# A change to a kernel

A Trainium2 kernel in raw Bass. Each change is traced through the code before it is run; then its result is given, and at the end why.

## The inputs

From the reference program:

~~~python
kernel_name = 'mk_flamingo_gated_d1_seqx_r4_1c35ac'
~~~

The reference program's inputs, by name, type and shape:

~~~text
x: float32 [32, 128, 512]
ctx_2048: float32 [32, 128, 512]
g_xattn: float32 [1]
g_ffn: float32 [1]
L0_xattn_Wq: float32 [512, 128]
L0_xattn_Wkv: float32 [1024, 128]
L0_xattn_Wout: float32 [128, 512]
L0_xattn_bout: float32 [128]
L0_ffn_w_gate: float32 [2048, 512]
L0_ffn_w_up: float32 [2048, 512]
L0_ffn_w_down: float32 [512, 2048]
~~~

## The kernel

This version passes the check below. Parts that the changes do not touch are left out, as marked.

~~~python
import concourse.bass as bass
from concourse import mybir
from contextlib import ExitStack
F32 = mybir.dt.float32
F16 = mybir.dt.float16
BF16 = mybir.dt.bfloat16
F8 = mybir.dt.float8e4
ALU = mybir.AluOpType
ACT = mybir.ActivationFunctionType
AX = mybir.AxisListType
def gated_cross_attention_and_bitlinear_ffn(
    nc, x, ctx, g_xattn, g_ffn, WqT, WkvT, WoutT, bout, w_gateT, w_upT, w_downT, hadamard, eye, y
):
    B, C, N = x.shape
    HID = WqT.shape[1]
    D = 64
    H = HID // D
    NP = H // 2
    NT = N // 128
    FF = w_gateT.shape[1]
    FC = FF // 128
    FS = FF // 512
    LN_EPS = 1e-5
    Q_EPS = 1e-5
    MAGIC = 1536.0
    EXP_SHIFT = 8.0
    cm = ExitStack()
    with cm:
        def sb(name, shape, dt):
            return cm.enter_context(nc.sbuf_tensor(name, shape, dt))
        def pb(name, shape, dt):
            return cm.enter_context(nc.psum_tensor(name, shape, dt))
        def sem(name):
            return cm.enter_context(nc.semaphore(name))
        eye32 = sb("eye32", [128, 128], F32)
        eye16 = sb("eye16", [128, 128], F16)
# ... lines 37 to 68 left out
        neg_max = sb("neg_max", [128, H, NT], F16)
        max_row = sb("max_row", [4 * NT, 2, 128], F16)
# ... lines 71 to 74 left out
        P = sb("P", [128, 2, 2 * N], F32)
        P_hl = sb("P_hl", [128, 2, 2, NT, N], F16)
        rsum = sb("rsum", [128, NT], F32)
        O = sb("O", [128, NT, HID], F32)
        OT = sb("OT", [128, 2, NP, N], F16)
# ... lines 80 to 86 left out
        xq = sb("xq", [128, N], F16)
        xqT = sb("xqT", [128, NT, 128], BF16)
        cs = sb("cs", [128, 8 + FS], F32)
        th = sb("th", [128, 2, 512], F32)
        hb = sb("hb", [128, 2, FF], F32)
        hT = sb("hT", [128, 2, FF], F16)
        hq = hb[:, 0, 0:FF // 2].bitcast(F16)
        hqT = hT[:, 0, :].bitcast(BF16).rearrange("p (a t) -> p a t", a=FC)
        yo = z[:, 1, :]
        A_BANKS, S_BANKS = 2, 2
        psA = pb("psA", [128, A_BANKS, 512], F32)
        psS = pb("psS", [128, S_BANKS, 512], F32)
        psO = pb("psO", [128, 2, 512], F32)
        psC = pb("psC", [128, 2, 512], F32)
        consts_in, attn_w_in = sem("consts_in"), sem("attn_w_in")
        had_copied = sem("had_copied")
        attn_w_split = sem("attn_w_split")
        raw_in = [sem("raw_in_0"), sem("raw_in_1"), sem("raw_in_2")]
        raw_summed, raw_rounded, abs_done = sem("raw_summed"), sem("raw_rounded"), sem("abs_done")
        w_chain = sem("w_chain")
        w_rowsum, w_sum = sem("w_rowsum"), sem("w_sum")
        ones_done, tb_done, tanh_done, w_ready, half_done = sem("ones_done"), sem("tb_done"), sem("tanh_done"), sem("w_ready"), sem("half_done")
        x_in, ctx_in, out_done = sem("x_in"), sem("ctx_in"), sem("out_done")
        a_chain = sem("a_chain")
        a_var, a_rstd = sem("a_var"), sem("a_rstd")
        a_hi, a_lo = sem("a_hi"), sem("a_lo")
        a_filled = sem("a_filled")
        a_split_hi = sem("a_split_hi")
        a_free = sem("a_free")
        heads_in, max_in = [sem("heads_in_0"), sem("heads_in_1")], [sem("max_in_0"), sem("max_in_1")]
        s_filled = sem("s_filled")
        p_done = sem("p_done")
        p_hi, p_lo = sem("p_hi"), sem("p_lo")
        p_used = sem("p_used")
        o_filled = sem("o_filled")
        o_rsum = sem("o_rsum")
        o_hi = sem("o_hi")
        o_free = sem("o_free")
# ... lines 125 to 139 left out
        A_ORDER = [("q", 0), ("k", 0)]
        for p in range(NP):
            between = {1: [("v", p)], 3: [("q", p + 1)], 5: [("k", p + 1)]} if p < NP - 1 else {1: [("v", p)]}
            for i in range(2 * NT):
                A_ORDER += [("max", 2 * NT * p + i)] + between.get(i, [])
            if p == NP // 2:
                A_ORDER.insert(len(A_ORDER) - 7, ("row", 0))
        A_ORDER += [("row", 1)]
        A_USES = len(A_ORDER)
        S_USES = H * NT
        HALF = H * NT // 2
        O_ORDER = []
        for h in range(H):
            O_ORDER.append(("pv", h))
            if h % 2 == 0 and h:
                O_ORDER.append(("oT", h // 2 - 1))
        O_USES = len(O_ORDER)
        C_ORDER = [("oT", NP - 1), ("out", 0), ("zT", 0), ("had", 0), ("xqT", 0)]
        for s in range(FS):
# ... lines 159 to 163 left out
        C_USES = len(C_ORDER)
        SCALAR_FREES = ("had", "had2")
        C_FREES_A = sum(name in SCALAR_FREES for name, _ in C_ORDER)
        C_FREES_V = C_USES - C_FREES_A - 1
        A_CHAIN, C_CHAIN = 2, 13
        FLY = 4
        def at(eng, s, per, n, k):
            v = n * per + k
            if isinstance(v, int):
                if v > 0:
                    eng.wait_ge(s, v)
                return
            eng.wait_ge(s, v)
        def before(u, uses, banks=2):
            return (0, u - banks) if u >= banks else (-1, max(v for v in range(uses) if v % banks == u % banks))
        def o_use(name, i):
            return O_ORDER.index((name, i))
        def c_use(name, i):
            return C_ORDER.index((name, i))
        def c_free_count(u):
            if u == C_USES - 1:
                return y_done, 1, 1
            mine = C_ORDER[u][0] in SCALAR_FREES
            count = sum((name in SCALAR_FREES) == mine for name, _ in C_ORDER[:u + 1])
            return (c_free_a, C_FREES_A, count) if mine else (c_free_v, C_FREES_V, count)
        def a_use(name, i):
            return A_ORDER.index((name, i))
        LAST_PROJECTION = max(u for u, (name, _) in enumerate(A_ORDER) if name in "qkv")
        def max_head(i):
            return 2 * (i // (2 * NT)) + i % 2
        def max_tile(i):
            return i // 2 % NT
        LOADS = [(m, piece) for m in range(3) for piece in (0, 1, 2, 3, 0)]
        W_STEPS = [("w_load", 0), ("w_load", 1), ("w_load", 2)]
        for m in range(3):
            i = 5 * m
            W_STEPS += [("w_abs", i), ("w_load", i + 3), ("w_abs", i + 1), ("w_abs", i + 2), ("w_abs", i + 3),
# ... lines 201 to 204 left out
        TICKS = H * NT
        PV_LAG = 5
        PLAN = [[] for _ in range(TICKS)]
# ... lines 208 to 211 left out
            PLAN[k].append((offset, "b_pv", (j // NT, j % NT)))
            if j % NT == NT - 1 and j // NT % 2 == 0 and j // NT:
                PLAN[k].append((offset, "b_oT", j // NT // 2 - 1))
        PLAN[PV_LAG + 3].append((0, "b_xb", 0))
        PLAN[0].append((0, "a_heads", 1))
        PLAN[1].append((0, "a_maxrow", 1))
        PLAN[PV_LAG + 4].append((2, "a_load", 0))
        for i, (name, j) in enumerate(A_ORDER[:-1]):
            step = {"max": "a_max", "row": "a_maxrow"}.get(name, "a_proj")
            PLAN[2 + i * (TICKS - 2) // (A_USES - 1)].append((1, step, (name, j) if step == "a_proj" else j))
        PLAN[17].append((1, "a_heads", 0))
        for k in range(TICKS):
            PLAN[k].append((0, "b_p", (k // NT, k % NT)))
        for k, name in ((28, "a_stat"), (29, "a_rstd"), (30, "a_norm"), (31, "a_lo")):
            PLAN[k].append((2, name, 0))
        C_START = PV_LAG
        for k, name, i in ([(0, "b_oT", NP - 1), (2, "b_out", 0), (2, "b_out", 1), (2, "b_out", 2), (2, "b_out", 3), (3, "c_stat", 0), (4, "c_rstd", 0), (4, "c_norm", 0),
                            (5, "c_z", 0), (7, "c_zT", 0), (8, "c_had", 0), (10, "c_xqT", 0)]
                           + [(11, "c_gate", 0), (11, "c_up", 0), (12, "c_gate", 1), (12, "c_up", 1),
# ... lines 231 to 237 left out
        def delayed(names):
            plan = [[x for x in tick if x[1] not in names] for tick in PLAN]
            for k, tick in enumerate(PLAN):
                late = [x for x in tick if x[1] in names]
                if k + 1 == TICKS:
                    late = [(offset - 1, name, i) for offset, name, i in late]
                plan[(k + 1) % TICKS][0:0] = late
            return plan
        def run(eng, steps_of, plan=PLAN):
            def iteration(t, parity, check):
                for k, tick in enumerate(plan):
                    for offset, name, i in tick:
                        if name in steps_of and (not check or 0 <= t + offset < B):
                            steps_of[name](t + offset, (parity + offset) % 2, i)
                    if check and t in (-1, 0):
                        part = (t + 1) * TICKS + k
                        for name, i in W_STEPS[part * len(W_STEPS) // (2 * TICKS):(part + 1) * len(W_STEPS) // (2 * TICKS)]:
                            if name in steps_of:
                                steps_of[name](i)
# ... lines 257 to 263 left out
        def butterfly(s):
            w = 128 << s
            a = hb[:, s % 2, :].rearrange("p (g two w) -> p g two w", two=2, w=w)
            o = hb[:, 1 - s % 2, :].rearrange("p (g two w) -> p g two w", two=2, w=w)
            return a, o
        def butterfly_waits(eng, n, s):
            if s == 0:
                at(eng, c_free_v, C_FREES_V, n, c_free_count(c_use("up", FS - 1))[2])
                at(eng, hq_done, 1, n, 0)
            else:
                at(eng, fly_v, FLY, n, s)
                at(eng, fly_p, FLY, n, s)
        def p_read(eng, n, h, jt):
            if jt < NT - 1:
                at(eng, p_used, H, n, h - 1)
            else:
                off, last = (0, h - 2) if h >= 2 else (-1, H + h - 2)
                at(eng, o_filled, O_USES, n, off * O_USES + o_use("pv", last) + 1)
        def columns_bank(p):
            return psO[:, o_use("oT", p) % 2, :] if p < NP - 1 else psC[:, c_use("oT", p) % 2, :]
        def columns_taken(eng, n, p):
            if p < NP - 1:
                at(eng, o_filled, O_USES, n, o_use("oT", p) + 1)
            else:
                at(eng, c_filled, C_USES, n, c_use("oT", p) + 1)
        def projected(u):
            return sum(name in "qkv" for name, _ in A_ORDER[:u + 1])
        def halves_of(tile, par):
            name, i = tile
            if name == "v":
                return v_hi[:, par, i, :, 0:D], v_lo[:, par, i, :, :]
            part = 0 if name == "q" else 2
            return qk[:, part, i, :], qk[:, part + 1, i, :]
        def shaped_as(dst, bank):
            return bank if len(dst.shape) == 2 else bank.rearrange("p (h d) -> p h d", h=H)
        block = cm.enter_context(nc.Block())
# ... lines 300 to 303 left out
        TERNARY = [(w_gateT, wg_t), (w_upT, wu_t), (w_downT, wd_t)]
        def piece_of(w, m, piece):
            kk = FF // TERNARY[m][1].shape[2]
            return w[:, piece * kk:(piece + 1) * kk, :]
        @block.sync
        def _(sp):
            for dst, src in ((eye32[:], eye), (th[:, 0, 0:128], hadamard),
                             (gates[:, 0:1], g_xattn.unsqueeze(0).to_broadcast([128, 1])),
                             (gates[:, 1:2], g_ffn.unsqueeze(0).to_broadcast([128, 1])),
                             (bo[:, 0:1], bout.unsqueeze(1))):
                sp.dma_start(dst, src).then_inc(consts_in, 16)
            sp.dma_start(attn_raw[:, 0:HID], WqT).then_inc(attn_w_in, 16)
            sp.dma_start(attn_raw[:, HID:3 * HID], WkvT).then_inc(attn_w_in, 16)
            sp.dma_start(attn_raw[:, 3 * HID:3 * HID + NP * C].rearrange("p (a c) -> p a c", a=NP),
                         WoutT.rearrange("(a p) c -> p a c", p=128)).then_inc(attn_w_in, 16)
            def w_load(i):
                m, piece = LOADS[i]
                w, t = TERNARY[m]
                if i >= 3:
                    before_m, j = divmod(i - 3, 5)
                    if j == 0:
                        sp.wait_ge(raw_summed, before_m + 1)
                    else:
                        sp.wait_ge(raw_rounded, 4 * before_m + j)
                sp.dma_start(raw[i % 3].rearrange("p (a f) -> p a f", f=t.shape[2]),
                             piece_of(w.rearrange("(a p) f -> p a f", p=128), m, piece)).then_inc(raw_in[i % 3], 16)
            def a_load(n, par, _):
                at(sp, xb_done, 1, n, -1)
                sp.dma_start(xt[:, par, :], x[n]).then_inc(x_in, 16)
                at(sp, a_lo, 2, n, 0)
                sp.dma_start(ct[:], ctx[n]).then_inc(ctx_in, 16)
            def a_heads(n, par, g):
                at(sp, a_free, A_USES, n, a_use("k", 2 * g + 1) + 1)
                sp.sem_inc(passed, 1)
                at(sp, s_filled, S_USES, n, (g + 1) * HALF - S_USES)
                pairs = slice(g * NP // 2, (g + 1) * NP // 2)
                for odd in range(2):
                    heads = slice(4 * g + odd, 4 * g + odd + 3, 2)
                    own = slice(D * odd, D * odd + D)
                    for part, dst in ((2, k1[0:D, heads, :]), (3, k1[D:2 * D, heads, :]), (0, q1[0:D, heads, :]),
                                      (0, q1[D:2 * D, heads, :]), (2, k2[0:D, heads, :]), (1, q2[0:D, heads, :])):
                        sp.dma_start(dst, qk[own, part, pairs, :]).then_inc(heads_in[g], 16)
            def a_maxrow(n, par, g):
                at(sp, a_free, A_USES, n, a_use("row", g) + 1)
                sp.sem_inc(passed, 1)
                at(sp, s_filled, S_USES, n, (g + 1) * HALF - S_USES)
                sp.dma_start(q2[D:D + 1, 4 * g:4 * g + 4, :], max_row[:, g, :]).then_inc(max_in[g], 16)
            def c_down(n, par, q):
                if q < FS - 1:
                    return
                at(sp, y_done, 1, n, 1)
                sp.dma_start(y[n], yo).then_inc(out_done, 16)
            run(sp, dict(w_load=w_load, a_load=a_load, a_heads=a_heads, a_maxrow=a_maxrow, c_down=c_down))
            sp.wait_ge(out_done, 16 * B)
        @block.gpsimd
        def _(pool):
            G = nc.gpsimd
            G.memset(minus_half[:], -0.5).then_inc(half_done, 1)
            G.memset(ln_eps[:], LN_EPS).then_inc(half_done, 1)
            pool.wait_ge(half_done, 2)
            def a_rstd_(n, par, _):
                at(pool, a_chain, A_CHAIN, n, 2)
                G.tensor_tensor(a_rs[:, 0:1], a_mv[:, 1:2], ln_eps[:], ALU.add).then_inc(a_var, 1)
                at(pool, a_var, 1, n, 1)
                at(pool, a_hi, 3, n, 0)
                G.tensor_tensor(a_rs[:, 1:2], a_rs[:, 0:1], minus_half[:], ALU.pow).then_inc(a_rstd, 1)
            def a_lo_(n, par, _):
                at(pool, a_filled, A_USES, n, LAST_PROJECTION + 1 - A_USES)
                at(pool, a_hi, 3, n, 2)
                G.tensor_tensor(x_hl[:, 1, :], xn[:], x_hl[:, 0, :], ALU.subtract).then_inc(a_lo, 1)
                at(pool, a_hi, 3, n, 3)
                G.tensor_tensor(c_hl[:, 1, :], ct[:], c_hl[:, 0, :], ALU.subtract).then_inc(a_lo, 1)
            def b_xb(n, par, _):
                at(pool, c_free_v, C_FREES_V, n, c_free_count(c_use("out", 0))[2] - C_FREES_V)
                at(pool, x_in, 16, n, 16)
                G.tensor_tensor(xb[:], xt[:, par, :], bo[:, 1:2].to_broadcast([128, N]), ALU.add).then_inc(xb_done, 1)
            def c_rstd_(n, par, _):
                at(pool, c_chain, C_CHAIN, n, 2)
                G.tensor_tensor(c_rs[:, 0:1], c_mv[:, 1:2], ln_eps[:], ALU.add).then_inc(c_var, 1)
                at(pool, c_var, 1, n, 1)
                G.tensor_tensor(c_rs[:, 1:2], c_rs[:, 0:1], minus_half[:], ALU.pow).then_inc(c_rstd, 1)
            def c_z(n, par, _):
                at(pool, c_chain, C_CHAIN, n, 3)
                at(pool, out_done, 16, n, 0)
                for stage in range(2):
                    w = 128 << stage
                    a = z[:, stage, :].rearrange("p (g two w) -> p g two w", two=2, w=w)
                    o = z[:, 1 - stage, :].rearrange("p (g two w) -> p g two w", two=2, w=w)
                    if stage:
                        at(pool, z_chain, 4, n, 2)
                    G.tensor_tensor(o[:, :, 0, :], a[:, :, 0, :], a[:, :, 1, :], ALU.add).then_inc(z_chain, 1)
                    G.tensor_tensor(o[:, :, 1, :], a[:, :, 0, :], a[:, :, 1, :], ALU.subtract).then_inc(z_chain, 1)
            def c_fly(n, par, s):
                butterfly_waits(pool, n, s)
                a, o = butterfly(s)
                G.tensor_tensor(o[:, :, 1, :], a[:, :, 0, :], a[:, :, 1, :], ALU.subtract).then_inc(fly_p, 1)
            def b_p(n, par, hj):
                h, jt = hj
                if jt % 2 == 0:
                    return
                c = (h * NT + jt) // 2
                p_read(pool, n, h, jt)
                at(pool, p_hi, S_USES // 2, n, c + 1)
                part = slice(jt - 1, jt + 1)
                G.tensor_tensor(P_hl[:, h % 2, 1, part, :], P[:, c % 2, :].rearrange("p (t i) -> p t i", t=2),
                                P_hl[:, h % 2, 0, part, :], ALU.subtract).then_inc(p_lo, 1)
            pool.wait_ge(tb_done, 1)
            run(pool, dict(b_p=b_p, a_rstd=a_rstd_, a_lo=a_lo_, b_xb=b_xb, c_rstd=c_rstd_, c_z=c_z, c_fly=c_fly),
                plan=delayed(("b_p",)))
        @block.vector
        def _(dve):
            V = nc.vector
# ... lines 416 to 421 left out
            dve.wait_ge(consts_in, 16 * 5)
            V.tensor_copy(eye16[:], eye32[:]).then_inc(ones_done, 1)
            V.tensor_copy(had16[:], th[:, 0, 0:128]).then_inc(had_copied, 1)
            links = [0]
            def link(ins):
                links[0] += 1
                ins.then_inc(w_chain, 1)
                dve.wait_ge(w_chain, links[0])
# ... lines 430 to 436 left out
            link(V.tensor_tensor(wqkv_lo[:], w_in, wqkv_hi[:], ALU.subtract))
            V.tensor_tensor(wo_lo, wo_in, wo_hi, ALU.subtract).then_inc(attn_w_split, 1)
            dve.wait_ge(tanh_done, 1)
            V.tensor_tensor(bo[:, 1:2], bo[:, 0:1], tg[:, 0:1], ALU.mult).then_inc(tb_done, 1)
            dve.wait_ge(tb_done, 1)
            dve.wait_ge(had_copied, 1)
            def w_scale(m):
                dve.wait_ge(abs_done, 4 * (m + 1))
                V.tensor_reduce(ws[:, 12:13], w_abs_sum[:], AX.X, ALU.add).then_inc(w_rowsum, 1)
                dve.wait_ge(w_sum, m + 1)
                link(V.tensor_scalar(ws[:, m:m + 1], psC[:, 0, 0:1], 1.0 / (N * FF), Q_EPS, ALU.mult, ALU.max))
                link(V.tensor_scalar(ws[:, 4 + m:5 + m], ws[:, m:m + 1], 0.5, None, ALU.mult))
                link(V.tensor_scalar(ws[:, 8 + m:9 + m], ws[:, m:m + 1], -0.5, None, ALU.mult))
            def w_round(i):
                m, piece = LOADS[i]
                t = piece_of(TERNARY[m][1], m, piece).rearrange("p a f -> p (a f)")
                dve.wait_ge(raw_in[i % 3], 16 * (i // 3 + 1))
                link(V.tensor_scalar(w_below, raw[i % 3], ws[:, 8 + m:9 + m], None, ALU.is_lt))
                V.scalar_tensor_tensor(t, raw[i % 3], ws[:, 4 + m:5 + m], w_below, ALU.is_gt,
                                       ALU.subtract, saturate=False).then_inc(raw_rounded, 1)
                dve.wait_ge(raw_rounded, 4 * m + i % 5)
            def w_finish(_):
                link(V.tensor_scalar(ws[:, 4:7], ws[:, 0:3], 1.0 / 127.0, None, ALU.mult))
                V.tensor_tensor(ws[:, 7:8], ws[:, 6:7], tg[:, 1:2], ALU.mult).then_inc(w_ready, 1)
                dve.wait_ge(w_ready, 1)
            def a_stat_(n, par, _):
                at(dve, x_in, 16, n, 16)
                V.bn_stats(a_stat[:], xt[:, par, :]).then_inc(a_chain, 1)
                at(dve, a_chain, A_CHAIN, n, 1)
                V.memset(idle[:], 0.0)
                V.bn_aggr(a_mv[:], a_stat[:]).then_inc(a_chain, 1)
            def a_norm(n, par, _):
                at(dve, a_rstd, 1, n, 1)
                V.tensor_scalar(xn[:], xt[:, par, :], a_mv[:, 0:1], a_rs[:, 1:2], ALU.subtract,
                                ALU.mult).then_inc(a_hi, 1)
                at(dve, a_hi, 3, n, 1)
                at(dve, a_filled, A_USES, n, LAST_PROJECTION + 1 - A_USES)
                V.tensor_copy(x_hl[:, 0, :], xn[:]).then_inc(a_hi, 1)
                at(dve, ctx_in, 16, n, 16)
                V.tensor_copy(c_hl[:, 0, :], ct[:]).then_inc(a_hi, 1)
            def a_proj(n, par, tile):
                u = A_ORDER.index(tile)
                at(dve, a_split_hi, 3 * NT, n, projected(u))
                hi, lo = halves_of(tile, par)
                V.tensor_tensor(lo, shaped_as(lo, psA[:, u % A_BANKS, :]), hi, ALU.subtract).then_inc(a_free, 1)
            def a_max(n, par, i):
                h, it, u = max_head(i), max_tile(i), a_use("max", i)
                if i % HALF == 0:
                    at(dve, a_filled, A_USES, n, a_use("row", i // HALF) + 1 - A_USES)
                at(dve, a_filled, A_USES, n, u + 1)
                V.tensor_reduce(neg_max[:, h, it:it + 1], psA[:, u % A_BANKS, :], AX.X, ALU.max,
                                negate=True).then_inc(a_free, 1)
            def a_maxrow(n, par, g):
                u = a_use("row", g)
                at(dve, a_filled, A_USES, n, u + 1)
                at(dve, max_in[g], 16, n, 0)
                V.tensor_copy(max_row[:, g, :], psA[0:4 * NT, u % A_BANKS, 0:64].bitcast(F16)).then_inc(a_free, 1)
            def b_pv(n, par, hi):
                h, it = hi
                if it != NT - 1:
                    return
                u = o_use("pv", h)
                at(dve, o_filled, O_USES, n, u + 1)
                o = psO[:, u % 2, 0:NT * (D + 1)].rearrange("p (t d) -> p t d", t=NT)
                at(dve, o_free, O_USES, n, u)
                V.reciprocal(rsum[:].unsqueeze(2), o[:, :, D:D + 1]).then_inc(o_rsum, 1)
                at(dve, o_rsum, H, n, h + 1)
                if h % 2 == 0:
                    columns_taken(dve, n - 1, h // 2)
                V.tensor_tensor(O[:, :, h * D:(h + 1) * D], o[:, :, 0:D],
                                rsum[:].unsqueeze(2).to_broadcast([128, NT, D]), ALU.mult).then_inc(o_free, 1)
            def b_oT(n, par, p):
                at(dve, o_hi, NP, n, p + 1)
                V.tensor_tensor(OT[:, 1, p, :], columns_bank(p), OT[:, 0, p, :],
                                ALU.subtract).then_inc(o_free if p < NP - 1 else c_free_v, 1)
            def b_out(n, par, p):
                if p < NP - 1:
                    return
                u = c_use("out", 0)
                at(dve, c_filled, C_USES, n, u + 1)
                at(dve, xb_done, 1, n, 1)
                at(dve, y_done, 1, n, 0)
                V.scalar_tensor_tensor(y1[:], psC[:, u % 2, :], tg[:, 0:1], xb[:], ALU.mult,
                                       ALU.add).then_inc(c_free_v, 1)
            def c_stat_(n, par, _):
                at(dve, c_free_v, C_FREES_V, n, c_free_count(c_use("out", 0))[2])
                V.bn_stats(c_stat[:], y1[:]).then_inc(c_chain, 1)
                at(dve, c_chain, C_CHAIN, n, 1)
                V.memset(idle[:], 0.0)
                V.bn_aggr(c_mv[:], c_stat[:]).then_inc(c_chain, 1)
            def c_norm(n, par, _):
                at(dve, c_rstd, 1, n, 1)
                at(dve, c_filled, C_USES, n, c_use("zT", 0) + 1 - C_USES)
                V.tensor_scalar(z[:, 0, :], y1[:], c_mv[:, 0:1], c_rs[:, 1:2], ALU.subtract,
                                ALU.mult).then_inc(c_chain, 1)
            def c_zT(n, par, _):
                at(dve, c_hi, 1 + FS, n, 1)
                V.tensor_tensor(zT[:, 1, :], psC[:, c_use("zT", 0) % 2, :], zT[:, 0, :],
                                ALU.subtract).then_inc(c_free_v, 1)
            def c_had(n, par, _):
                u = c_use("had", 0)
                at(dve, c_filled, C_USES, n, u + 1)
                V.tensor_reduce(cs[:, 0:1], psC[:, u % 2, :], AX.X, ALU.max,
                                apply_absolute_value=True).then_inc(c_chain, 1)
                at(dve, c_chain, C_CHAIN, n, 4)
                V.tensor_scalar(cs[:, 1:2], cs[:, 0:1], float(N) ** -0.5, Q_EPS, ALU.mult,
                                ALU.max).then_inc(c_chain, 1)
                at(dve, c_chain, C_CHAIN, n, 5)
                V.reciprocal(cs[:, 2:3], cs[:, 1:2]).then_inc(c_chain, 1)
# ... lines 546 to 550 left out
            def c_xqT(n, par, _):
                u = c_use("xqT", 0)
                at(dve, c_filled, C_USES, n, u + 1)
                V.tensor_scalar(xqT[:, :, :].rearrange("p a t -> p (a t)"), psC[:, u % 2, 0:N // 2].bitcast(F16),
                                MAGIC, None, ALU.subtract).then_inc(c_free_v, 1)
            def c_gate(n, par, s):
                g = c_use("gate", s)
                at(dve, th_done, FS, n, s + 1)
                V.scalar_tensor_tensor(th[:, 1, :], th[:, 0, :], 1.0, psC[:, g % 2, :], ALU.add,
                                       ALU.mult).then_inc(c_free_v, 1)
            def c_up(n, par, s):
                g, u = c_use("gate", s), c_use("up", s)
                at(dve, c_free_v, C_FREES_V, n, c_free_count(g)[2])
                at(dve, xq_scale, 2, n, 2)
                at(dve, c_filled, C_USES, n, u + 1)
                V.scalar_tensor_tensor(hb[:, 0, 512 * s:512 * s + 512], th[:, 1, :], cs[:, 6:7], psC[:, u % 2, :],
                                       ALU.mult, ALU.mult).then_inc(c_free_v, 1)
            def c_fly(n, par, s):
                butterfly_waits(dve, n, s)
                a, o = butterfly(s)
                V.tensor_tensor(o[:, :, 0, :], a[:, :, 0, :], a[:, :, 1, :], ALU.add).then_inc(fly_v, 1)
            def c_hT(n, par, q):
                at(dve, c_hi, 1 + FS, n, 2 + q)
                fl = slice(512 * q, 512 * q + 512)
                V.tensor_tensor(hT[:, 1, fl], psC[:, c_use("hT", q) % 2, :], hT[:, 0, fl],
                                ALU.subtract).then_inc(c_free_v, 1)
            def c_had2(n, par, q):
                at(dve, c_free_a, C_FREES_A, n, c_free_count(c_use("had2", q))[2])
                V.tensor_reduce(cs[:, 8 + q:9 + q], hb[:, 1, 512 * q:512 * q + 512], AX.X, ALU.max,
                                apply_absolute_value=True).then_inc(f2_max, 1)
            def c_hq(n, par, _):
                at(dve, f2_max, FS, n, FS)
                V.tensor_reduce(cs[:, 0:1], cs[:, 8:8 + FS], AX.X, ALU.max).then_inc(c_chain, 1)
                at(dve, c_chain, C_CHAIN, n, 9)
                V.tensor_scalar(cs[:, 1:2], cs[:, 0:1], 128.0 ** -0.5, Q_EPS, ALU.mult, ALU.max).then_inc(c_chain, 1)
                at(dve, c_chain, C_CHAIN, n, 10)
                V.reciprocal(cs[:, 2:3], cs[:, 1:2]).then_inc(c_chain, 1)
# ... lines 588 to 593 left out
            def c_hqT(n, par, q):
                u = c_use("hqT", q)
                at(dve, c_filled, C_USES, n, u + 1)
                V.tensor_scalar(hqT[:, 4 * q:4 * q + 4, :].rearrange("p a t -> p (a t)"),
                                psC[:, u % 2, 0:256].bitcast(F16), MAGIC, None, ALU.subtract).then_inc(c_free_v, 1)
            def c_down(n, par, q):
                if q < FS - 1:
                    return
                at(dve, c_filled, C_USES, n, C_USES)
                at(dve, out_done, 16, n, 0)
                V.scalar_tensor_tensor(yo, psC[:, (C_USES - 1) % 2, :], cs[:, 7:8], y1[:], ALU.mult,
                                       ALU.add).then_inc(y_done, 1)
# ... lines 606 to 611 left out
        def _(act):
            S = nc.scalar
            act.wait_ge(consts_in, 16 * 5)
            S.activation(tg[:], gates[:], ACT.Tanh).then_inc(tanh_done, 1)
            act.wait_ge(ones_done, 7)
            def w_abs(i):
                m, piece = LOADS[i]
                act.wait_ge(raw_in[i % 3], 16 * (i // 3 + 1))
                if piece == 0:
                    act.wait_ge(had_copied, 1)
                    if m:
                        act.wait_ge(w_rowsum, m)
                S.activation(raw_abs[:], raw[i % 3], ACT.Abs, accum_out=w_abs_sum[:, piece:piece + 1]).then_inc(abs_done, 1)
                act.wait_ge(abs_done, 4 * m + piece + 1)
                if piece == 0:
                    S.copy(w_seen[:], w_abs_sum[:, 0:1]).then_inc(raw_summed, 1)
            def a_proj(n, par, tile):
                u = A_ORDER.index(tile)
                at(act, a_filled, A_USES, n, u + 1)
                name, i = tile
                if name == "q":
                    if i % 2 == 0:
                        at(act, heads_in[i // 2], 16 * 12, n, 0)
                elif name == "v" and i == 0:
                    at(act, o_filled, O_USES, n, o_use("pv", H - 1) + 1 - 2 * O_USES)
                hi, _ = halves_of(tile, par)
                S.copy(hi, shaped_as(hi, psA[:, u % A_BANKS, :])).then_inc(a_split_hi, 1)
            def b_s(n, par, hj):
                h, jt = hj
                u = h * NT + jt
                c = u // 2
                at(act, s_filled, S_USES, n, u + 1)
                if jt % 2 == 0:
                    at(act, p_lo, S_USES // 2, n, c - 1)
                S.activation(P[:, c % 2, (jt % 2) * N:(jt % 2 + 1) * N], psS[:, u % S_BANKS, :], ACT.Exp,
                             bias=shift[:]).then_inc(p_done, 1)
            def b_p(n, par, hj):
                h, jt = hj
                u = h * NT + jt
                c = u // 2
                if jt % 2:
                    p_read(act, n, h, jt)
                    at(act, p_done, S_USES, n, u + 1)
                    S.copy(P_hl[:, h % 2, 0, jt - 1:jt + 1, :],
                           P[:, c % 2, :].rearrange("p (t i) -> p t i", t=2)).then_inc(p_hi, 1)
            def b_oT(n, par, p):
                columns_taken(act, n, p)
                at(act, c_filled, C_USES, n, c_use("out", 0) + 1 - C_USES)
                S.copy(OT[:, 0, p, :], columns_bank(p)).then_inc(o_hi, 1)
            def c_zT(n, par, _):
                at(act, c_filled, C_USES, n, c_use("zT", 0) + 1)
                S.copy(zT[:, 0, :], psC[:, c_use("zT", 0) % 2, :]).then_inc(c_hi, 1)
            def c_had(n, par, _):
                at(act, xq_scale, 2, n, 1)
                S.activation(xq[:], psC[:, c_use("had", 0) % 2, :], ACT.Identity, bias=magic[:],
                             scale=cs[:, 3:4]).then_inc(c_free_a, 1)
            def c_gate(n, par, s):
                g = c_use("gate", s)
                at(act, c_filled, C_USES, n, g + 1)
                at(act, c_free_v, C_FREES_V, n, c_free_count(g)[2] - 1)
                S.activation(th[:, 0, :], psC[:, g % 2, :], ACT.Tanh, scale=cs[:, 4:5]).then_inc(th_done, 1)
            def c_hT(n, par, q):
                u = c_use("hT", q)
                at(act, c_filled, C_USES, n, u + 1)
                S.copy(hT[:, 0, 512 * q:512 * q + 512], psC[:, u % 2, :]).then_inc(c_hi, 1)
            def c_had2(n, par, q):
                u = c_use("had2", q)
                at(act, c_filled, C_USES, n, u + 1)
                S.copy(hb[:, 1, 512 * q:512 * q + 512], psC[:, u % 2, :]).then_inc(c_free_a, 1)
            act.wait_ge(attn_w_split, 1)
            run(act, dict(w_abs=w_abs, a_proj=a_proj, b_s=b_s, b_p=b_p, b_oT=b_oT, c_zT=c_zT, c_had=c_had, c_gate=c_gate, c_hT=c_hT,
                          c_had2=c_had2), plan=delayed(("c_had",)))
        @block.tensor
        def _(pe):
            mm = nc.tensor.matmul
            def split(out, a_hi, a_lo, b_hi, b_lo, first=True, last=True):
                mm(out, a_hi, b_hi, start=first, stop=False)
                mm(out, a_lo, b_hi, start=False, stop=False)
                return mm(out, a_hi, b_lo, start=False, stop=last)
            pe.wait_ge(ones_done, 7)
            pe.wait_ge(attn_w_split, 1)
            def w_scale(m):
                pe.wait_ge(w_rowsum, m + 1)
                mm(psC[:, 0, 0:1], ones32[:], ws[:, 12:13], start=True, stop=True).then_inc(w_sum, 1)
            def w_finish(_):
                pe.wait_ge(w_ready, 1)
            def a_bank(n, use):
                off, u = before(use, A_USES, A_BANKS)
                at(pe, a_free, A_USES, n, off * A_USES + u + 1)
                return psA[:, use % A_BANKS, :]
            def a_proj(n, par, tile):
                use = A_ORDER.index(tile)
                out = a_bank(n, use)
                if use == 0:
                    at(pe, a_hi, 3, n, 3)
                    at(pe, a_lo, 2, n, 2)
                name, i = tile
                cols = slice(128 * i, 128 * i + 128)
                if name == "v":
                    v = slice(2 * HID, 3 * HID)
                    last = split(out, c_hl[:, 0, cols], c_hl[:, 1, cols], wqkv_hi[:, v], wqkv_lo[:, v])
                else:
                    w = slice(cols.start + HID * (name == "k"), cols.stop + HID * (name == "k"))
                    of = x_hl if name == "q" else c_hl
                    last = split(out, wqkv_hi[:, w], wqkv_lo[:, w], of[:, 0, :], of[:, 1, :])
                last.then_inc(a_filled, 1)
            def a_max(n, par, i):
                h, it, use = max_head(i), max_tile(i), a_use("max", i)
                out = a_bank(n, use)
                if i % (2 * NT) == 0:
                    at(pe, a_split_hi, 3 * NT, n, projected(a_use("k", h // 2)))
                rows = slice(D * (h % 2), D * (h % 2) + D)
                mm(out, qk[rows, 0, h // 2, 128 * it:128 * it + 128], qk[rows, 2, h // 2, :],
                   start=True, stop=True).then_inc(a_filled, 1)
            def a_maxrow(n, par, g):
                use = a_use("row", g)
                a_bank(n, use)
                at(pe, a_free, A_USES, n, a_use("max", (g + 1) * HALF - 1) + 1)
                nc.tensor.transpose(psA[0:4 * NT, use % A_BANKS, 0:64].bitcast(F16),
                                    neg_max[:, 4 * g:4 * g + 4, :].rearrange("p h t -> p (h t)"),
                                    eye16[:]).then_inc(a_filled, 1)
            def b_s(n, par, hj):
                h, jt = hj
                use = h * NT + jt
                if jt == 0 and h % 4 == 0:
                    at(pe, heads_in[h // 4], 16 * 12, n, 16 * 12)
                    at(pe, max_in[h // 4], 16, n, 16)
                off, u = before(use, S_USES, S_BANKS)
                at(pe, p_done, S_USES, n, off * S_USES + u + 1)
                keys = slice(128 * jt, 128 * jt + 128)
                mm(psS[:, use % S_BANKS, :], k1[:, h, keys], q1[:, h, :], start=True, stop=False)
                mm(psS[:, use % S_BANKS, :], k2[:, h, keys], q2[:, h, :], start=False, stop=True).then_inc(s_filled, 1)
            def b_pv(n, par, hj):
                h, jt = hj
                use = o_use("pv", h)
                if jt == 0:
                    off, u = before(use, O_USES)
                    at(pe, o_free, O_USES, n, off * O_USES + u + 1)
                    if h == 0:
                        at(pe, a_free, A_USES, n, a_use("v", NT - 1) + 1)
                if jt % 2 == 0:
                    at(pe, p_lo, S_USES // 2, n, (h * NT + jt) // 2 + 1)
                if jt == 0:
                    mm(psO[:, use % 2, 0:NT * (D + 1)], zeros[:, 0:128], zeros[:], start=True, stop=False)
                for it in range(NT):
                    out = psO[:, use % 2, it * (D + 1):(it + 1) * (D + 1)]
                    hi, lo = (P_hl[:, h % 2, half, jt, 128 * it:128 * it + 128] for half in range(2))
                    mm(out, hi, v_hi[:, par, jt, h, :], start=False, stop=False)
                    mm(out[:, 0:D], hi, v_lo[:, par, jt, h, :], start=False, stop=False)
                    last = mm(out, lo, v_hi[:, par, jt, h, :], start=False,
                              stop=jt == NT - 1 and it == NT - 1)
                if jt == 1:
                    last.then_inc(p_used, 1)
                elif jt == NT - 1:
                    last.then_inc(o_filled, 1)
            def c_bank(n, name, i):
                use = c_use(name, i)
                off, u = before(use, C_USES)
                s, per, count = c_free_count(u)
                at(pe, s, per, n, off * per + count)
                return psC[:, use % 2, :]
            def b_oT(n, par, p):
# ... lines 774 to 780 left out
                for it in range(NT):
                    last = nc.tensor.transpose(out[:, 128 * it:128 * it + 128], O[:, it, 128 * p:128 * p + 128],
                                               eye32[:])
                last.then_inc(filled, 1)
            def b_out(n, par, p):
                if p == 0:
                    c_bank(n, "out", 0)
                    at(pe, o_free, O_USES, n, O_USES)
                elif p == NP - 1:
                    at(pe, c_free_v, C_FREES_V, n, c_free_count(c_use("oT", NP - 1))[2])
                last = split(psC[:, c_use("out", 0) % 2, :], wout_hi[:, p, :], wout_lo[:, p, :],
                             OT[:, 0, p, :], OT[:, 1, p, :], p == 0, p == NP - 1)
                if p == NP - 1:
                    last.then_inc(c_filled, 1)
            def c_zT(n, par, _):
                out = c_bank(n, "zT", 0)
                at(pe, z_chain, 4, n, 4)
                for b in range(NT):
                    last = nc.tensor.transpose(out[:, 128 * b:128 * b + 128], z[:, 0, 128 * b:128 * b + 128], eye32[:])
                last.then_inc(c_filled, 1)
            def hadamard128(out, t, col):
                mm(out, t[:, 0, col:col + 128], had16[:], start=True, stop=False)
                return mm(out, t[:, 1, col:col + 128], had16[:], start=False, stop=True)
            def c_had(n, par, _):
                out = c_bank(n, "had", 0)
                at(pe, c_free_v, C_FREES_V, n, c_free_count(c_use("zT", 0))[2])
                for b in range(NT):
                    last = hadamard128(out[:, 128 * b:128 * b + 128], zT, 128 * b)
                last.then_inc(c_filled, 1)
            def c_xqT(n, par, _):
                out = c_bank(n, "xqT", 0)
                at(pe, c_free_a, C_FREES_A, n, 1)
                for b in range(NT):
                    last = nc.tensor.transpose(out[:, 64 * b:64 * b + 64].bitcast(F16), xq[:, 128 * b:128 * b + 128],
                                               eye16[:])
                last.then_inc(c_filled, 1)
            def features(n, name, s, w):
                out = c_bank(n, name, s)
                pe.sem_inc(pe_passed, 1)
                for b in range(NT):
                    last = mm(out, xqT[:, b, :], w[:, b, 512 * s:512 * s + 512], start=b == 0, stop=b == NT - 1)
                last.then_inc(c_filled, 1)
            def c_gate(n, par, s):
                if s == 0:
                    at(pe, c_free_v, C_FREES_V, n, c_free_count(c_use("xqT", 0))[2])
                features(n, "gate", s, wg_t)
            def c_up(n, par, s):
                features(n, "up", s, wu_t)
            def c_hT(n, par, q):
                out = c_bank(n, "hT", q)
                if q == 0:
                    at(pe, fly_v, FLY, n, FLY)
                    at(pe, fly_p, FLY, n, FLY)
                for b in range(4):
                    last = nc.tensor.transpose(out[:, 128 * b:128 * b + 128],
                                               hb[:, 0, 512 * q + 128 * b:512 * q + 128 * b + 128], eye32[:])
                last.then_inc(c_filled, 1)
            def c_had2(n, par, q):
                out = c_bank(n, "had2", q)
                at(pe, c_free_v, C_FREES_V, n, c_free_count(c_use("hT", q))[2])
                for b in range(4):
                    last = hadamard128(out[:, 128 * b:128 * b + 128], hT, 512 * q + 128 * b)
                last.then_inc(c_filled, 1)
            def c_hqT(n, par, q):
                out = c_bank(n, "hqT", q)
                at(pe, hq_done, 1, n, 1)
                for b in range(4):
                    last = nc.tensor.transpose(out[:, 64 * b:64 * b + 64].bitcast(F16),
                                               hq[:, 512 * q + 128 * b:512 * q + 128 * b + 128], eye16[:])
                last.then_inc(c_filled, 1)
            def c_down(n, par, q):
                if q == 0:
# ... lines 853 to 865 left out
def kernel(x, ctx_2048, g_xattn, g_ffn, L0_xattn_Wq, L0_xattn_Wkv, L0_xattn_Wout, L0_xattn_bout,
# ... lines 867 to 881 left out
    args = {k: nc.dram_tensor("in_" + k, v.shape, mybir.dt.from_np(v.dtype), kind="ExternalInput").ap()
            for k, v in arrays.items()}
    y = nc.dram_tensor("out_y", x.shape, F32, kind="ExternalOutput").ap()
# ... lines 885 to 888 left out
~~~

## The check

Each version is built for the chip and then run in the instruction-level simulator with its race detector on. The run must end, and the outputs must be finite and agree with the reference within bounds. A version can fail by a data race, a semaphore race, a deadlock, NaN or inf, wrong values, a read of memory that it has not written, or a refusal by the build. The simulator fills memory that was never written with NaN and refuses most reads of bytes that still belong to an earlier tile.

## Change 1, to the kernel above

~~~diff
--- before.py
+++ after.py
@@ -93,8 +93,9 @@
         hq = hb[:, 0, 0:FF // 2].bitcast(F16)
         hqT = hT[:, 0, :].bitcast(BF16).rearrange("p (a t) -> p a t", a=FC)
         yo = z[:, 1, :]
-        A_BANKS, S_BANKS = 2, 2
-        psA = pb("psA", [128, A_BANKS, 512], F32)
+        J_BANKS, M_BANKS, S_BANKS = 1, 2, 1
+        psJ = pb("psJ", [128, J_BANKS, 512], F32)
+        psM = pb("psM", [128, M_BANKS, 512], F32)
         psS = pb("psS", [128, S_BANKS, 512], F32)
         psO = pb("psO", [128, 2, 512], F32)
         psC = pb("psC", [128, 2, 512], F32)
@@ -110,9 +111,9 @@
         a_chain = sem("a_chain")
         a_var, a_rstd = sem("a_var"), sem("a_rstd")
         a_hi, a_lo = sem("a_hi"), sem("a_lo")
-        a_filled = sem("a_filled")
+        j_filled, m_filled = sem("j_filled"), sem("m_filled")
         a_split_hi = sem("a_split_hi")
-        a_free = sem("a_free")
+        j_free, m_free = sem("j_free"), sem("m_free")
         heads_in, max_in = [sem("heads_in_0"), sem("heads_in_1")], [sem("max_in_0"), sem("max_in_1")]
         s_filled = sem("s_filled")
         p_done = sem("p_done")
@@ -146,6 +147,9 @@
                 A_ORDER.insert(len(A_ORDER) - 7, ("row", 0))
         A_ORDER += [("row", 1)]
         A_USES = len(A_ORDER)
+        J_ORDER = [use for use in A_ORDER if use[0] in "qkv"]
+        M_ORDER = [use for use in A_ORDER if use[0] not in "qkv"]
+        J_USES, M_USES = len(J_ORDER), len(M_ORDER)
         S_USES = H * NT
         HALF = H * NT // 2
         O_ORDER = []
@@ -186,9 +190,10 @@
             mine = C_ORDER[u][0] in SCALAR_FREES
             count = sum((name in SCALAR_FREES) == mine for name, _ in C_ORDER[:u + 1])
             return (c_free_a, C_FREES_A, count) if mine else (c_free_v, C_FREES_V, count)
-        def a_use(name, i):
-            return A_ORDER.index((name, i))
-        LAST_PROJECTION = max(u for u, (name, _) in enumerate(A_ORDER) if name in "qkv")
+        def j_use(name, i):
+            return J_ORDER.index((name, i))
+        def m_use(name, i):
+            return M_ORDER.index((name, i))
         def max_head(i):
             return 2 * (i // (2 * NT)) + i % 2
         def max_tile(i):
@@ -218,7 +223,7 @@
         PLAN[PV_LAG + 4].append((2, "a_load", 0))
         for i, (name, j) in enumerate(A_ORDER[:-1]):
             step = {"max": "a_max", "row": "a_maxrow"}.get(name, "a_proj")
-            PLAN[2 + i * (TICKS - 2) // (A_USES - 1)].append((1, step, (name, j) if step == "a_proj" else j))
+            PLAN[2 + (i > 0) + max(i - 1, 0) * (TICKS - 3) // (A_USES - 2)].append((1, step, (name, j) if step == "a_proj" else j))
         PLAN[17].append((1, "a_heads", 0))
         for k in range(TICKS):
             PLAN[k].append((0, "b_p", (k // NT, k % NT)))
@@ -286,8 +291,6 @@
                 at(eng, o_filled, O_USES, n, o_use("oT", p) + 1)
             else:
                 at(eng, c_filled, C_USES, n, c_use("oT", p) + 1)
-        def projected(u):
-            return sum(name in "qkv" for name, _ in A_ORDER[:u + 1])
         def halves_of(tile, par):
             name, i = tile
             if name == "v":
@@ -333,7 +336,7 @@
                 at(sp, a_lo, 2, n, 0)
                 sp.dma_start(ct[:], ctx[n]).then_inc(ctx_in, 16)
             def a_heads(n, par, g):
-                at(sp, a_free, A_USES, n, a_use("k", 2 * g + 1) + 1)
+                at(sp, j_free, J_USES, n, j_use("k", 2 * g + 1) + 1)
                 sp.sem_inc(passed, 1)
                 at(sp, s_filled, S_USES, n, (g + 1) * HALF - S_USES)
                 pairs = slice(g * NP // 2, (g + 1) * NP // 2)
@@ -344,7 +347,7 @@
                                       (0, q1[D:2 * D, heads, :]), (2, k2[0:D, heads, :]), (1, q2[0:D, heads, :])):
                         sp.dma_start(dst, qk[own, part, pairs, :]).then_inc(heads_in[g], 16)
             def a_maxrow(n, par, g):
-                at(sp, a_free, A_USES, n, a_use("row", g) + 1)
+                at(sp, m_free, M_USES, n, m_use("row", g) + 1)
                 sp.sem_inc(passed, 1)
                 at(sp, s_filled, S_USES, n, (g + 1) * HALF - S_USES)
                 sp.dma_start(q2[D:D + 1, 4 * g:4 * g + 4, :], max_row[:, g, :]).then_inc(max_in[g], 16)
@@ -368,7 +371,7 @@
                 at(pool, a_hi, 3, n, 0)
                 G.tensor_tensor(a_rs[:, 1:2], a_rs[:, 0:1], minus_half[:], ALU.pow).then_inc(a_rstd, 1)
             def a_lo_(n, par, _):
-                at(pool, a_filled, A_USES, n, LAST_PROJECTION + 1 - A_USES)
+                at(pool, j_filled, J_USES, n, 0)
                 at(pool, a_hi, 3, n, 2)
                 G.tensor_tensor(x_hl[:, 1, :], xn[:], x_hl[:, 0, :], ALU.subtract).then_inc(a_lo, 1)
                 at(pool, a_hi, 3, n, 3)
@@ -470,27 +473,27 @@
                 V.tensor_scalar(xn[:], xt[:, par, :], a_mv[:, 0:1], a_rs[:, 1:2], ALU.subtract,
                                 ALU.mult).then_inc(a_hi, 1)
                 at(dve, a_hi, 3, n, 1)
-                at(dve, a_filled, A_USES, n, LAST_PROJECTION + 1 - A_USES)
+                at(dve, j_filled, J_USES, n, 0)
                 V.tensor_copy(x_hl[:, 0, :], xn[:]).then_inc(a_hi, 1)
                 at(dve, ctx_in, 16, n, 16)
                 V.tensor_copy(c_hl[:, 0, :], ct[:]).then_inc(a_hi, 1)
             def a_proj(n, par, tile):
-                u = A_ORDER.index(tile)
-                at(dve, a_split_hi, 3 * NT, n, projected(u))
+                u = j_use(*tile)
+                at(dve, a_split_hi, J_USES, n, u + 1)
                 hi, lo = halves_of(tile, par)
-                V.tensor_tensor(lo, shaped_as(lo, psA[:, u % A_BANKS, :]), hi, ALU.subtract).then_inc(a_free, 1)
+                V.tensor_tensor(lo, shaped_as(lo, psJ[:, u % J_BANKS, :]), hi, ALU.subtract).then_inc(j_free, 1)
             def a_max(n, par, i):
-                h, it, u = max_head(i), max_tile(i), a_use("max", i)
+                h, it, u = max_head(i), max_tile(i), m_use("max", i)
                 if i % HALF == 0:
-                    at(dve, a_filled, A_USES, n, a_use("row", i // HALF) + 1 - A_USES)
-                at(dve, a_filled, A_USES, n, u + 1)
-                V.tensor_reduce(neg_max[:, h, it:it + 1], psA[:, u % A_BANKS, :], AX.X, ALU.max,
-                                negate=True).then_inc(a_free, 1)
+                    at(dve, m_filled, M_USES, n, m_use("row", i // HALF) + 1 - M_USES)
+                at(dve, m_filled, M_USES, n, u + 1)
+                V.tensor_reduce(neg_max[:, h, it:it + 1], psM[:, u % M_BANKS, :], AX.X, ALU.max,
+                                negate=True).then_inc(m_free, 1)
             def a_maxrow(n, par, g):
-                u = a_use("row", g)
-                at(dve, a_filled, A_USES, n, u + 1)
+                u = m_use("row", g)
+                at(dve, m_filled, M_USES, n, u + 1)
                 at(dve, max_in[g], 16, n, 0)
-                V.tensor_copy(max_row[:, g, :], psA[0:4 * NT, u % A_BANKS, 0:64].bitcast(F16)).then_inc(a_free, 1)
+                V.tensor_copy(max_row[:, g, :], psM[0:4 * NT, u % M_BANKS, 0:64].bitcast(F16)).then_inc(m_free, 1)
             def b_pv(n, par, hi):
                 h, it = hi
                 if it != NT - 1:
@@ -626,8 +629,8 @@
                 if piece == 0:
                     S.copy(w_seen[:], w_abs_sum[:, 0:1]).then_inc(raw_summed, 1)
             def a_proj(n, par, tile):
-                u = A_ORDER.index(tile)
-                at(act, a_filled, A_USES, n, u + 1)
+                u = j_use(*tile)
+                at(act, j_filled, J_USES, n, u + 1)
                 name, i = tile
                 if name == "q":
                     if i % 2 == 0:
@@ -635,7 +638,7 @@
                 elif name == "v" and i == 0:
                     at(act, o_filled, O_USES, n, o_use("pv", H - 1) + 1 - 2 * O_USES)
                 hi, _ = halves_of(tile, par)
-                S.copy(hi, shaped_as(hi, psA[:, u % A_BANKS, :])).then_inc(a_split_hi, 1)
+                S.copy(hi, shaped_as(hi, psJ[:, u % J_BANKS, :])).then_inc(a_split_hi, 1)
             def b_s(n, par, hj):
                 h, jt = hj
                 u = h * NT + jt
@@ -695,13 +698,15 @@
                 mm(psC[:, 0, 0:1], ones32[:], ws[:, 12:13], start=True, stop=True).then_inc(w_sum, 1)
             def w_finish(_):
                 pe.wait_ge(w_ready, 1)
-            def a_bank(n, use):
-                off, u = before(use, A_USES, A_BANKS)
-                at(pe, a_free, A_USES, n, off * A_USES + u + 1)
-                return psA[:, use % A_BANKS, :]
+            def m_bank(n, use):
+                off, u = before(use, M_USES, M_BANKS)
+                at(pe, m_free, M_USES, n, off * M_USES + u + 1)
+                return psM[:, use % M_BANKS, :]
             def a_proj(n, par, tile):
-                use = A_ORDER.index(tile)
-                out = a_bank(n, use)
+                use = j_use(*tile)
+                off, u = before(use, J_USES, J_BANKS)
+                at(pe, j_free, J_USES, n, off * J_USES + u + 1)
+                out = psJ[:, use % J_BANKS, :]
                 if use == 0:
                     at(pe, a_hi, 3, n, 3)
                     at(pe, a_lo, 2, n, 2)
@@ -714,22 +719,21 @@
                     w = slice(cols.start + HID * (name == "k"), cols.stop + HID * (name == "k"))
                     of = x_hl if name == "q" else c_hl
                     last = split(out, wqkv_hi[:, w], wqkv_lo[:, w], of[:, 0, :], of[:, 1, :])
-                last.then_inc(a_filled, 1)
+                last.then_inc(j_filled, 1)
             def a_max(n, par, i):
-                h, it, use = max_head(i), max_tile(i), a_use("max", i)
-                out = a_bank(n, use)
+                h, it, use = max_head(i), max_tile(i), m_use("max", i)
+                out = m_bank(n, use)
                 if i % (2 * NT) == 0:
-                    at(pe, a_split_hi, 3 * NT, n, projected(a_use("k", h // 2)))
+                    at(pe, a_split_hi, J_USES, n, j_use("k", h // 2) + 1)
                 rows = slice(D * (h % 2), D * (h % 2) + D)
                 mm(out, qk[rows, 0, h // 2, 128 * it:128 * it + 128], qk[rows, 2, h // 2, :],
-                   start=True, stop=True).then_inc(a_filled, 1)
+                   start=True, stop=True).then_inc(m_filled, 1)
             def a_maxrow(n, par, g):
-                use = a_use("row", g)
-                a_bank(n, use)
-                at(pe, a_free, A_USES, n, a_use("max", (g + 1) * HALF - 1) + 1)
-                nc.tensor.transpose(psA[0:4 * NT, use % A_BANKS, 0:64].bitcast(F16),
+                use = m_use("row", g)
+                at(pe, m_free, M_USES, n, max(m_use("max", (g + 1) * HALF - 1), use - M_BANKS) + 1)
+                nc.tensor.transpose(psM[0:4 * NT, use % M_BANKS, 0:64].bitcast(F16),
                                     neg_max[:, 4 * g:4 * g + 4, :].rearrange("p h t -> p (h t)"),
-                                    eye16[:]).then_inc(a_filled, 1)
+                                    eye16[:]).then_inc(m_filled, 1)
             def b_s(n, par, hj):
                 h, jt = hj
                 use = h * NT + jt
@@ -748,7 +752,7 @@
                     off, u = before(use, O_USES)
                     at(pe, o_free, O_USES, n, off * O_USES + u + 1)
                     if h == 0:
-                        at(pe, a_free, A_USES, n, a_use("v", NT - 1) + 1)
+                        at(pe, j_free, J_USES, n, j_use("v", NT - 1) + 1)
                 if jt % 2 == 0:
                     at(pe, p_lo, S_USES // 2, n, (h * NT + jt) // 2 + 1)
                 if jt == 0:
~~~

### Trace

1. Hunks in order.
   - PSUM: `psA` (2 banks) becomes `psJ` (1) and `psM` (2), and `psS` drops from 2 banks to 1.
   - Semaphores: `a_filled` and `a_free` split into `j_filled`/`m_filled` and `j_free`/`m_free`.
   - New lists `J_ORDER`, `M_ORDER`; `j_use`, `m_use` replace `a_use`; `LAST_PROJECTION` and `projected` go.
   - The `PLAN` tick formula changes.
   - SP: `a_heads`, `a_maxrow` wait on `j_free`, `m_free`.
   - Pool and DVE: `a_lo_`, `a_norm` wait on `j_filled` at `n, 0`.
   - DVE `a_proj`, `a_max`, `a_maxrow`, ACT `a_proj`, and PE `a_proj`, `a_max`, `a_maxrow`, `b_pv` take the new banks, indices and counts.

2. Sizes. Banks of 512 F32 and `shaped_as` give N = HID = 512, so H=8, NP=4, NT=4. `A_ORDER` is q0,k0 at 0,1; max0,max1,v0 at 2,3,4; q1 at 7; k1 at 10; v1 at 15; q2 at 18; k2 at 21; v2 at 26. After p=2 the length is 35, so row 0 goes in at 28, before max19. Then q3 is 30, k3 33, v3 38, max31 44, row1 45; A_USES=46. `J_ORDER` is q0,k0,v0,q1,k1,v1,q2,k2,v2,q3,k3,v3: 12 = 3*NT, the old period of `a_split_hi`. "max" and "row" are not substrings of "qkv", so M_USES=34, with row0 at 19, max31 at 32 and row1 at 33.

3. PSUM space: 1+2+1+2+2 = 8 banks of 2 KiB, exactly the 16 KiB per partition. The old sum was 2+2+2+2 = 8 also. It fits. Semaphores grow by two; the printed list is far below 256.

4. Plan ticks. i=0 gives 2; i=1 gives 3; i=2 gives 3+29//44=3; v0 (i=4) gives 3+87//44=4; k1 (i=10) gives 3+261//44=8; row0 (i=28) gives 3+783//44=20; v3 (i=38) gives 3+1073//44=27; max31 (i=44) gives 3+1247//44=31. No index passes 31, and the order is monotone. `a_heads` 0 at tick 17 follows k1 at 8, and `a_norm` at 30 follows v3 at 27. Row1 stays in `PLAN[1]` at offset 0, before the next q0 at tick 2.

5. Does `psJ` with one bank get overwritten early? PE calls `before(use, 12, 1)`: use 0 gives (-1, 11), waiting for n*12; use 1 gives (0,0), waiting for 1; use 6 waits for 6; use 11 waits for 11. `j_free` is incremented only by the DVE subtract, which first waits `a_split_hi >= n*12+u+1`, set by the ACT copy, which waits `j_filled >= n*12+u+1`. So PE, ACT and DVE take the bank strictly in turn, and neither race nor bank collision is left.

6. `psM`. Use 0 waits n*34-34+32+1 = n*34-1, the read of max31, last user of bank 0. Use 1 waits n*34, the copy of row1 in bank 1. Use 18 waits 17. Row0, use 19, now has a single wait: max(15, 17)+1 = 18, which covers the previous user of bank 1 (use 17) and all sixteen maxima. Use 21 waits 20, the copy of row0. Row1 waits max(32,31)+1 = 33. The removed `a_bank` wait is contained in the max. 34 is even, so bank parity agrees from batch to batch.

7. `psS` with one bank. `b_s` use 0 waits `p_done >= n*32`, use 1 waits 1, use 31 waits 31; ACT reads bank 0 on every use. Each score pair starts only after the previous exp finished. The two matmuls of a pair share the bank with `start=True` then `start=False`, and nothing else starts a group there.

8. Can the tighter waits close a cycle? PE `b_s(k)` needs exp k-1, an earlier step of the plan. Exp 2c waits for `p_lo` c-1, that is chunk c-2, whose pool step is at tick 2c-3, delayed to the start of 2c-2. That chunk's `p_read` for head h, jt=1 needs pv(h-2) jt=1 at tick 4h-2, and jt=3 needs tick 4h; both precede ticks 4h+2 and 4h+4. PE projection u needs DVE's step u-1, also earlier. Unless `C_START` shifts it, ACT's delayed `c_had` enters at the start of tick 9 and needs DVE's tick-8 step, not PE's score of tick 9. Every changed wait points back in plan order or along PE to ACT to DVE to SP within one step. The lines that place `b_s` are left out; in any order that keeps its uses ascending, the argument holds.

9. Lost order: the old ACT wait on `a_filled` counted all earlier `a_max` matmuls. Now ACT writes q0 of batch n into `qk[:,0]` after `j_filled` only, while PE maxima of batch n-1 read those bytes. PE issued them before the q0 projection, whose last matmul increments `j_filled`. The Trainium skill (TensorE: Matmul & The Clock Gate) states that MATMULs start and complete in program order, so the increment covers them. The kernel already depends on it: `split` increments only on its third matmul. DMA readers of `qk` are covered by `heads_in[i // 2]` at 192*n.

10. `x_hl` and `c_hl`: `at(dve, j_filled, 12, n, 0)` waits for twelve projections of every earlier batch, the last being v3. The old bound was v3 too. Pool waits likewise. For n=0 the wait disappears, with no earlier reader.

11. Reads of fresh data. `a_heads` g=0 waits `j_free` 5 (q0,k0,v0,q1,k1); g=1 waits 11, covering q3 (index 9) and k3 (10). Each DVE subtract follows its ACT copy, so high and low halves are both written. `a_max` of pair 1 waits `a_split_hi` 5, what `projected` gave. `b_pv` waits 12, all v tiles. v0 of batch n still waits on pv(7) of batch n-2, in tick 4, where `b_pv` is appended first; PE order agrees.

12. `neg_max`: i=0 waits m_filled n*34+20-34, row0 of the previous batch; i=16 waits n*34, row1. Those transposes read heads 0-3 and 4-7, matching `max_head`. `max_row` is written after `max_in[g]` reaches 16*n and read by SP after `m_free` of the row: 20 or 34.

13. Semaphore races: `j_filled`, `m_filled` rise only on PE, `j_free`, `m_free` only on DVE, in list order. Next-batch `heads_in` increments still need `s_filled`, which follows PE's wait. No added wait count on an instruction: PE `a_proj` keeps its three, `a_maxrow` drops one.

14. Legality: the transpose still writes F16 at unit step from the bank's start, and DVE reads a single PSUM tensor per instruction. Parts of `b_oT`, `c_down`, `c_had`, `c_hq`, `run` and `kernel` are left out; no printed line uses a removed name.

15. Weighing: no fault was found. The riskiest change is ACT overwriting `qk` while earlier maxima no longer count in its semaphore, closed by `last.then_inc(j_filled, 1)` behind in-order PE completion. Next is the single-bank `psS`, closed by the `p_done` wait. The forecast is a pass.

Verdict before the run: it passes the check (chance of passing: 91 in 100).

### Result

The version passed the check.

## Why change 1 passed

A near version failed with a data race:

~~~text
PsumBankConflict: PSUM bank conflict (core 0): DVE READ(psM) and the earlier PE WRITE(psM) both use PSUM bank 2, partitions 0-31, and nothing orders them: the earlier instruction is PE instruction #48 and engine DVE is only synchronized with PE instructions through #43.
Prior Instruction I-6278 :  PE Matmult wait:S[m_free]>=16 out=[dt.float16@psM_set+1024:[[2048, 16], [1, 128]]] in=[dt.float16@eye16_set:[[128, 128], [1, 128]], dt.float16@neg_max_set:[[32, 128], [1, 16]]] start_tensor_calc=True stop_tensor_calc=True is_transpose=True tile_size=(128, 32) tile_position=(0, 0)  update:S[m_filled]++1
[cut]
~~~

From that version to this one:

~~~diff
--- before.py
+++ after.py
@@ -224,5 +224,5 @@
         for i, (name, j) in enumerate(A_ORDER[:-1]):
             step = {"max": "a_max", "row": "a_maxrow"}.get(name, "a_proj")
-            PLAN[2 + i * (TICKS - 2) // (A_USES - 1)].append((1, step, (name, j) if step == "a_proj" else j))
+            PLAN[2 + (i > 0) + max(i - 1, 0) * (TICKS - 3) // (A_USES - 2)].append((1, step, (name, j) if step == "a_proj" else j))
         PLAN[17].append((1, "a_heads", 0))
         for k in range(TICKS):
@@ -731,5 +731,5 @@
             def a_maxrow(n, par, g):
                 use = m_use("row", g)
-                at(pe, m_free, M_USES, n, m_use("max", (g + 1) * HALF - 1) + 1)
+                at(pe, m_free, M_USES, n, max(m_use("max", (g + 1) * HALF - 1), use - M_BANKS) + 1)
                 nc.tensor.transpose(psM[0:4 * NT, use % M_BANKS, 0:64].bitcast(F16),
                                     neg_max[:, 4 * g:4 * g + 4, :].rearrange("p h t -> p (h t)"),
~~~

The easiest place to break was the PE transpose in `a_maxrow`, which lost its `a_bank` call. Row 0 is use 19 of `M_ORDER`, because max0 to max18 precede it, so it lands in bank 19 % 2 = 1 of `psM`. The previous user of that bank is use 17, max17. Its DVE reduce must finish first, which takes `m_free` to 18 in batch 0. The input `neg_max` needs only max15, a count of 16. The line `max(m_use("max", (g + 1) * HALF - 1), use - M_BANKS) + 1` gives max(15, 17) + 1 = 18 and covers both.

The near version waited for the input alone. Its message shows the transpose with `wait:S[m_free]>=16`, writing PSUM bank 2, which is the second bank of `psM` if `psJ` holds bank 0. The DVE read is not named; it is likely the reduce of max17. Row 1 was safe either way: max31 is use 32, giving 33, while its bank needs 32. In the passing kernel before the change, `a_bank(n, use)` supplied the missing wait.

The deciding rule, that engines sharing a bank and quadrant must be ordered, is in the message and in the Trainium skill (PSUM — Partial Sum Buffer).

On a chip. No chip run of this version is shown, and a pass in the simulator leaves that open.

The trace in hindsight. Step 6 decided it: it recounted use 19, previous user 17 and the wait of 18, and found the removed `a_bank` wait inside the max. The near version, whose transpose waits for 16, confirms that the term matters; its other differing line moves steps between ticks and changes no bank or wait count. Step 15 ranked the `qk` overwrite as riskiest, though its closing argument in step 9 holds. One clause is shown false by printed code: step 8 ends by saying that its argument holds in any order that keeps the uses of `b_s` ascending. Exp 4 waits for `p_lo` 1, which needs ACT's own `b_p` of (0, 1), so a plan with use 4 before that step would hang ACT although the uses ascend. Step 8 rests partly on left-out lines: the ticks of `b_pv`, and "enters at the start of tick 9", since the code that places the C steps, perhaps shifted by `C_START`, is not printed. Step 11's "`b_pv` is appended first" rests on the same lines. The pass settles the deadlock doubt of step 8 for the simulator.

To carry over. When a PSUM bank wait is merged with an input wait on the same semaphore, compute both counts for every use, and check that the merged wait takes the larger, above all where a use is inserted later than its inputs.
